# A change to a kernel

A Trainium2 kernel in Tile. Each change is traced through the code before it is run; then its result is given, and at the end why.

## The inputs

The reference program's inputs, by name, type and shape:

~~~text
x: float32 [3327, 512]
adj: int32 [3327, 3327]
L0_gnn_W: float32 [512, 512]
L0_gnn_a: float32 [128]
L0_gnn_gamma: float32 [512]
L0_gnn_beta: float32 [512]
L1_gnn_W_self: float32 [512, 512]
L1_gnn_b_self: float32 [512]
L1_gnn_W_nb: float32 [512, 512]
L1_gnn_b_nb: float32 [512]
L1_gnn_W_comb: float32 [1024, 512]
L1_gnn_b_comb: float32 [512]
L2_gnn_W: float32 [8, 512, 64]
L2_gnn_a1: float32 [8, 64]
L2_gnn_a2: float32 [8, 64]
L3_gnn_W: float32 [8, 512, 64]
L3_gnn_a: float32 [8, 128]
~~~

## The kernel

This version passes the check below. Parts that the changes do not touch are left out, as marked.

~~~python
from contextlib import ExitStack
from itertools import chain, zip_longest
import concourse.bass as bass
import concourse.tile as tile
from concourse import mybir
from concourse.masks import make_identity
from concourse._compat import with_exitstack
F32 = mybir.dt.float32
BF16 = mybir.dt.bfloat16
F32R = mybir.dt.float32r
I32 = mybir.dt.int32
I8 = mybir.dt.int8
# ... lines 13 to 19 left out
PSUM = bass.MemoryType.PSUM
DRAM = bass.MemoryType.DRAM
P = 128
H = 8
F = 64
D = H * F
KC = D // P
BANK = 512
# ... lines 28 to 32 left out
RANGE = 7
GB = 64
# ... lines 35 to 46 left out
HALF = 64
BATCH = 4
WB = 16
NSHIFT = 8
LNB = 5
ROW = H * (F + 1) + H
UNIT = 3
SLOTS = 2
# ... lines 55 to 59 left out
SMALL = 53.0
# ... lines 61 to 63 left out
def general(ctx: ExitStack, tc: tile.TileContext, t: dict, out: bass.AP):
    nc = tc.nc
    N = out.shape[0]
    NP = t["x"].shape[0]
# ... lines 68 to 93 left out
    with tc.tile_pool(name="setup", bufs=2) as sp, tc.tile_pool(name="setup1", bufs=1) as s1, tc.tile_pool(
# ... lines 95 to 123 left out
    def normed(pool, xin, c):
# ... lines 125 to 130 left out
        rs = pool.tile([P, 1], F32, name="ln_rs", tag="ln_rs", bufs=3)
# ... lines 132 to 135 left out
    def gat(layer, xin, W, a_i, a_j, finish):
        with ExitStack() as lx:
            keep = lx.enter_context(tc.tile_pool(name=f"keep{layer}", bufs=1))
            ldram = lx.enter_context(tc.tile_pool(name=f"ldram{layer}", bufs=1, space=DRAM))
# ... lines 140 to 156 left out
            with tc.tile_pool(name=f"proj{layer}", bufs=1) as pp, tc.tile_pool(
                name=f"proj_ps{layer}", bufs=2, space=PSUM
            ) as pps:
                Wt = pp.tile([P, KC, D], F32, name="Wt")
                nc.sync.dma_start(Wt, W.rearrange("(kc p) o -> p kc o", p=P))
                WA = pp.tile([P, KC, 2 * H], F32, name="WA")
                for k, a in enumerate((a_i, a_j)):
                    ab = pp.tile([P, D], F32, name="a_bc", tag="a_bc", bufs=2)
# ... lines 165 to 190 left out
            with tc.tile_pool(name=f"mx{layer}", bufs=2) as mp, tc.tile_pool(
# ... lines 192 to 223 left out
            with tc.tile_pool(name=f"att{layer}", bufs=2) as ap, tc.tile_pool(
                name=f"acc_ps{layer}", bufs=2, space=PSUM
            ) as aps, tc.tile_pool(name=f"ot_ps{layer}", bufs=2, space=PSUM) as ops:
                for r0, nb in ranges:
# ... lines 228 to 230 left out
                    hp = ap.tile([P, RANGE, D], F32, name="hp", tag="hp", bufs=1)
# ... lines 232 to 272 left out
    def elu_into(xin, dst):
        def finish(r0, nb, hp, pool):
            for b in range(nb):
                c = r0 + b
                k = used(c) if dst is out else P
                xr = pool.tile([P, D], F32, name="fin_x", tag="fin_x")
                nc.sync.dma_start(xr, xin[c * P : (c + 1) * P, :])
                ng = pool.tile([P, D], F32, name="fin_e", tag="fin_e")
                nc.vector.tensor_scalar_min(ng, hp[:, b, :], 0.0)
                nc.scalar.activation(ng, ng, AF.Exp)
                nc.vector.tensor_scalar_add(ng, ng, -1.0)
                nc.vector.scalar_tensor_tensor(ng, hp[:, b, :], 0.0, ng, ALU.max, ALU.add)
                nc.vector.tensor_tensor(xr, xr, ng, ALU.add)
                nc.sync.dma_start(dst[c * P : c * P + k, :], xr[:k, :])
# ... lines 287 to 293 left out
    with tc.tile_pool(name="bn", bufs=1) as bp, tc.tile_pool(name="bn_ps", bufs=1, space=PSUM) as bps:
# ... lines 295 to 297 left out
        gam = bp.tile([P, D], F32, name="gam")
        nc.sync.dma_start(gam, t["L0_gnn_gamma"].partition_broadcast(P))
        bet = bp.tile([P, D], F32, name="bet")
# ... lines 301 to 325 left out
    G = 2
    GW = G * P
    JH = 2
    with ExitStack() as sx:
        hh_pool = sx.enter_context(tc.tile_pool(name="sage_h", bufs=1))
        hh = hh_pool.tile([P, NB, D], F32, name="sage_h")
        with tc.tile_pool(name="sage_ln", bufs=1) as lp:
# ... lines 333 to 415 left out
class Products:
    def __init__(self, tc, t, pool, wp):
        self.nc, self.t, self.wp = tc.nc, t, wp
        self.WA = []
        for l in range(3):
            WA = pool.tile([P, KC, 2 * H], F32, name=f"WA{l}")
            self.WA.append(WA)
        self.ok = pool.tile([1, 1], I32, name="ok")
        nc = self.nc
        hi = wp.tile([P, KC, H], I32, name="wa_hi")
        nc.gpsimd.iota(hi, pattern=[[P, KC], [-F, H]], base=0, channel_multiplier=1)
        self.own = wp.tile([P, KC, H], F32, name="wa_own")
        lt = wp.tile([P, KC, H], F32, name="wa_lt")
        nc.vector.tensor_scalar(self.own, hi, 0.0, None, ALU.is_ge)
        nc.vector.tensor_scalar(lt, hi, float(F), None, ALU.is_lt)
        nc.vector.tensor_tensor(self.own, self.own, lt, ALU.mult)
    def layer(self, l, wps, tag):
        nc, wp, t = self.nc, self.wp, self.t
# ... lines 434 to 437 left out
        ab = wp.tile([P, KC, 2, H], F32, name="wa_ab", tag="wa_ab", bufs=2)
# ... lines 439 to 451 left out
    def bound(self, wps, tag):
        nc, wp = self.nc, self.wp
# ... lines 454 to 474 left out
class Lists:
    def __init__(self, NP):
        self.G = NP // GB
        assert len(PLAN) == self.G
        PG = P // GB
        self.first, self.n, self.at, self.nm = [], 0, [], 0
        for g, (dense, mixed, pure) in enumerate(PLAN):
            self.first.append(self.n)
            self.n += mixed + pure
            self.at.append(self.nm)
            self.nm += dense + mixed + pure
        self.runs = []
        for g, (_, mixed, pure) in enumerate(PLAN):
            cap = mixed + pure
            if self.runs and self.runs[-1][2] == cap:
                self.runs[-1][1] += 1
            else:
                self.runs.append([g, 1, cap])
        NB = NP // P
        self.order = []
        for k in range((NB - 1) // 2):
            self.order += [k, NB - 2 - k]
        if (NB - 1) % 2:
            self.order.append((NB - 1) // 2)
        self.order.append(NB - 1)
        self.edge, used = {}, [0] * PG
        for b in self.order:
            for u in range(PG):
                g = b * PG + u
                self.edge[g] = used[u]
                used[u] += PLAN[g][2]
        self.used, self.ne = used, max(used)
# ... lines 507 to 550 left out
class Projection:
    def __init__(self, tc, cs, N, wl, xin, W, WA, table, r_dram, r3, pool, psum, hb=2):
        self.__dict__.update(locals())
        nc = tc.nc
        self.Wt = pool.tile([P, KC, D], F32, name="fWt")
        nc.sync.dma_start(self.Wt, W.rearrange("(kc p) o -> p kc o", p=P))
        self.NB = xin.shape[0] // P
        self.hs = pool.tile([P, self.NB, KC], F32, name="hs")
    def stats(self, q):
        nc, pp, k = self.tc.nc, self.pool, q % LNB
# ... lines 561 to 576 left out
    def norms(self):
        nc = self.tc.nc
        if self.step is not None:
            c0, n, mv, xs, step = self.step
# ... lines 581 to 589 left out
        self.step, self.have, self.turns, self.hT, self.wh, self.row, self.r = None, {}, 0, {}, {}, {}, {}
# ... lines 591 to 594 left out
    def first(self):
        nc, pp, p = self.tc.nc, self.pool, self.turns
        if 0 <= p - 3 < self.NB:
            c = p - 3
            row, wh = self.row[c], self.wh.pop(c)
# ... lines 600 to 603 left out
            nc.sync.dma_start(self.table[c * P : (c + 1) * P, :ROW], self.row.pop(c).bitcast(I32))
            self.r[c] = self.r[c]()
        self.norms()
        if 0 <= p - 1 < self.NB:
            c = p - 1
            tp = self.psum.tile([P, KC, P], F32, name="h_ps", tag="h_ps", bufs=self.hb)
# ... lines 610 to 615 left out
            del self.have[c]
    def second(self):
        nc, pp, pps, p, WA, wl = self.tc.nc, self.pool, self.psum, self.turns, self.WA, self.wl
        self.turns += 1
        if p < self.NB:
            xt, rs, ng = self.have[p]
            nc.scalar.activation(xt, xt, AF.Identity, scale=rs, bias=ng)
        if 0 <= p - 3 < self.NB:
            c = p - 3
            tr = pps.tile([2 * H, P], F32, name="tr_ps", tag="sd_ps", bufs=2)
            rs, last = self.r.pop(c)
            nc.tensor.transpose(tr, rs, self.cs["ident"])
            last()
            rr = pp.tile([2 * H, P], F32, name="r_row", tag="r_row", bufs=2)
            nc.scalar.copy(rr, tr)
            n = P // GB
            nc.sync.dma_start(
                self.r_dram[c * n : (c + 1) * n, :, :, :].rearrange("g t h i -> (t h) g i"),
                rr.rearrange("h (g i) -> h g i", i=GB),
            )
        if 0 <= p - 2 < self.NB:
            c = p - 2
            hT = self.hT.pop(c)
            self.mean(c, hT)
            sd = pps.tile([P, 2 * H], F32, name="sd_ps", tag="sd_ps", bufs=2)
            for kc in range(KC):
                nc.tensor.matmul(sd, hT[:, kc, :], WA[wl][:, kc, :], start=(kc == 0), stop=(kc == KC - 1))
            wh = pps.tile([P, D], F32, name="wh_ps", tag="wh_ps", bufs=2)
# ... lines 644 to 650 left out
            sf = pp.tile([P, H], F32, name="s_col", tag="s_col", bufs=2)
            nc.vector.tensor_scalar(sf, sd[:, :H], -SMALL, SMALL, ALU.max, ALU.min)
            self.wh[c], self.row[c], self.r[c] = wh, row, halves(nc, pp, self.cs, sf, self.r3[:, c, :])
        self.stats(p + LNB)
    def mean(self, c, hT):
        nc, pp = self.tc.nc, self.pool
        if c == self.NB - 1:
            hm = pp.tile([P, KC, 1], F32, name="hm")
            nc.vector.tensor_reduce(hm[:, :, 0], self.hs.rearrange("p c k -> p k c"), AX.X, ALU.add)
            k = self.N - c * P
            nc.vector.tensor_scalar_mul(hT[:, :, k : k + 1], hm, 1.0 / self.N)
def rsqrt(nc, pool, cs, v, scale=1.0, bufs=3):
# ... lines 663 to 667 left out
    def step():
        h = pool.tile([P, n], F32, name="rs_h", tag=f"rs_h{n}", bufs=bufs)
        nc.vector.tensor_scalar(h, v, -0.5 * scale, -0.5 * EPS, ALU.mult, ALU.add)
        if n == 1:
            nc.vector.tensor_scalar(g, y, y, h, ALU.mult, ALU.mult)
        else:
            nc.vector.tensor_tensor(g, y, y, ALU.mult)
            nc.vector.tensor_tensor(g, g, h, ALU.mult)
        nc.vector.scalar_tensor_tensor(y, g, 1.5, y, ALU.add, ALU.mult)
        return y
    return step
def halves(nc, pool, cs, sf, r3):
    rf = pool.tile([P, H], F32, name="r_full", tag="r_full", bufs=2)
    rs = pool.tile([P, 2, H], F32, name="r_half", tag="r_half", bufs=2)
    rd = pool.tile([P, H], F32, name="r_rest", tag="r_rest", bufs=2)
    nc.scalar.activation(rf, sf, AF.Exp, scale=0.8, bias=cs["down"])
    nc.scalar.copy(rs.bitcast(F32R)[:, 0, :], rf)
    nc.scalar.copy(r3[:, 0:H], rf)
    def other():
        nc.vector.tensor_tensor(rs.bitcast(F32R)[:, 1, :], rf, rs[:, 0, :], ALU.subtract)
        nc.vector.tensor_tensor(rd, rf, r3[:, 0:H], ALU.subtract)
        nc.scalar.copy(r3[:, H : 2 * H], rd)
        return rs.rearrange("p t h -> p (t h)"), last
    def last():
# ... lines 692 to 698 stand in the diff
            self.ab = pool.tile([P, 2, D], F32, name=f"ab{wl}")
            for k, a in enumerate(ab):
                nc.sync.dma_start(self.ab[:, k, :], a.partition_broadcast(P))
        self.NB = table.shape[0] // P
        self.Wt = pool.tile([P, KC, D], F32, name=f"fWt{wl}")
        nc.sync.dma_start(self.Wt, W.rearrange("(kc p) o -> p kc o", p=P))
        self.hs = pool.tile([P, self.NB, KC], F32, name=f"hs{wl}")
        self.early, self.ready, self.spare, self.taken, self.gone = [], [], None, {}, []
    def begin(self, c, xt):
        self.early.append((self.norm_by_columns if self.spare is not None or self.ab is not None else self.norm)(c, xt))
    def busy(self):
        return self.early or self.ready
    def hurry(self, spare):
        self.spare = spare
    def bank(self, shape, name, k):
        if self.spare is not None:
            return self.spare[k][: shape[0], : shape[1]]
        return self.psum.tile(shape, F32, name=name, tag="p_ps", bufs=self.pb)
    def tick(self):
        if self.spare is not None:
            for g in self.ready[:2]:
                if next(g) is None:
# ... lines 721 to 729 stand in the diff
                    self.gone.append(g)
            while self.gone:
                g = self.gone.pop()
                self.ready.remove(g)
# ... lines 734 to 743 stand in the diff
            if hx is not None:
                self.early.remove(g)
                self.ready.append((self.rest if self.ab is None else self.rest_by_rows)(*hx))
    def drain(self):
        while self.early or self.ready:
            self.tick()
    mean = Projection.mean
    def norm_by_columns(self, c, xt):
        nc, pp, cs = self.tc.nc, self.pool, self.cs
# ... lines 753 to 756 left out
        step = rsqrt(nc, pp, cs, mv[:, 1:2])
        yield
        y = step()
# ... lines 760 to 763 left out
        yield c, hx
    def norm(self, c, xt):
        nc, pp, cs = self.tc.nc, self.pool, self.cs
# ... lines 767 to 771 left out
        step = rsqrt(nc, pp, cs, st[:, 2:3], 1.0 / D)
        yield
        yield
        y = step()
        if c == self.NB - 1:
            nc.vector.tensor_tensor(y, y, cs["real"], ALU.mult)
        yield
# ... lines 779 to 781 left out
        yield c, hx
    def rest_by_rows(self, c, hx):
        nc, pp = self.tc.nc, self.pool
        tp = self.psum.tile([P, KC, P], F32, name="p_ps", tag="p_ps", bufs=self.pb)
# ... lines 786 to 790 left out
        yield True
        self.mean(c, hT)
        wh = self.psum.tile([P, D], F32, name="p_wh", tag="p_ps", bufs=self.pb)
        for kc in range(KC):
            nc.tensor.matmul(wh, hT[:, kc, :], self.Wt[:, kc, :], start=(kc == 0), stop=(kc == KC - 1))
        yield True
        pr = pp.tile([P, 2, D], F32, name="sd_pr", tag="sd_pr", bufs=1)
        nc.vector.tensor_tensor(pr, wh.unsqueeze(1).to_broadcast([P, 2, D]), self.ab, ALU.mult)
        sd = pp.tile([P, 2 * H], F32, name="sd_col", tag="sd_col", bufs=2)
        nc.vector.tensor_reduce(sd, pr.rearrange("p k (h f) -> p (k h) f", f=F), AX.X, ALU.add)
        sf = pp.tile([P, H], F32, name="s_col", tag="s_col", bufs=2)
        nc.vector.tensor_scalar(sf, sd[:, :H], -SMALL, SMALL, ALU.max, ALU.min)
# ... lines 803 to 807 left out
        rs = halves(nc, pp, self.cs, sf, self.r3[:, c, :])
        yield True
# ... lines 810 to 812 left out
        nc.sync.dma_start(self.table[c * P : (c + 1) * P, :ROW], row.bitcast(I32))
        rs, last = rs()
        yield True
        last()
        tr = self.psum.tile([2 * H, P], F32, name="p_tr", tag="p_ps", bufs=self.pb)
        nc.tensor.transpose(tr, rs, self.cs["ident"])
        rr = pp.tile([2 * H, P], F32, name="r_row", tag="r_row", bufs=2)
        nc.scalar.copy(rr, tr)
        n = P // GB
        nc.sync.dma_start(
            self.r_dram[c * n : (c + 1) * n, :, :, :].rearrange("g t h i -> (t h) g i"),
            rr.rearrange("h (g i) -> h g i", i=GB),
        )
        yield None
    def rest(self, c, hx):
        nc, pp, WA, wl = self.tc.nc, self.pool, self.WA, self.wl
        tp = self.psum.tile([P, KC, P], F32, name="p_ps", tag="p_ps", bufs=self.pb)
# ... lines 830 to 834 left out
        yield True
        self.mean(c, hT)
        sd = self.bank([P, BANK], "p_sd", 0)
        for kc in range(KC):
            nc.tensor.matmul(sd[:, : 2 * H], hT[:, kc, :], WA[wl][:, kc, :], start=(kc == 0), stop=(kc == KC - 1))
        row = pp.tile([P, ROW], F32, name="v_row", tag="v_row", bufs=2)
        V = row[:, : H * (F + 1)].rearrange("p (h f) -> p h f", f=F + 1)
        d = sd[:, H : 2 * H]
        nc.scalar.activation(V[:, :, F : F + 1], d.rearrange("p (h o) -> p h o", o=1), AF.Exp)
        nc.scalar.activation(row[:, H * (F + 1) :], d, AF.Exp, scale=-0.8, bias=self.cs["down"])
# ... lines 845 to 856 stand in the diff
            )
        else:
# ... lines 859 to 869 stand in the diff
        n = P // GB
        nc.sync.dma_start(
            self.r_dram[c * n : (c + 1) * n, :, :, :].rearrange("g t h i -> (t h) g i"),
            rr.rearrange("h (g i) -> h g i", i=GB),
        )
        yield None
@with_exitstack
def lists(ctx, tc, t, ls, cs, N, prods, table, proj, idx, rdeg):
    nc = tc.nc
    NP = t["adj"].shape[0]
    NB = NP // P
    G, NCH = ls.G, ls.n
    rows = 2 * HALF
    bits = (NP - 1).bit_length()
    WO = max(m + p for _, m, p in PLAN) * P
    NT = -(-NCH // P)
    NW = P // WB
    PG = P // GB
    ident = cs["ident"]
    dram = ctx.enter_context(tc.tile_pool(name="lists_dram", bufs=1, space=DRAM))
    la = dram.tile([NT * P, P], F32, name="list_a")
    lb = dram.tile([NT * P, P], F32, name="list_b")
    with tc.tile_pool(name="lset", bufs=1) as lp:
        rev = lp.tile([P, P], F32, name="rev")
        ri = lp.tile([P, P], I32, name="rev_i")
# ... lines 895 to 907 left out
        wi = lp.tile([P, NW], I32, name="wsel_i")
        wsel = lp.tile([P, NW + PG], BF16, name="wsel")
# ... lines 910 to 919 left out
        for u in range(PG):
            nc.vector.memset(wsel[u * GB : (u + 1) * GB, NW + u : NW + u + 1], 1.0)
# ... lines 922 to 926 left out
        before = lp.tile([P, P], BF16, name="before")
# ... lines 928 to 943 left out
        with tc.tile_pool(name="lset0", bufs=1) as ap, tc.tile_pool(
            name="lset_ps", bufs=2, space=PSUM
        ) as lps, tc.manual_schedule(engines={ET.PE, ET.DVE, ET.Activation}):
# ... lines 947 to 950 left out
            def compare(c):
                if c < NB:
                    a = ap.tile([P, NP], I32, name="adj_i", tag="adj_i", bufs=3)
# ... lines 954 to 963 left out
            def alone(c):
                nc.vector.tensor_scalar(masks[c][:, N : N + 1], rdeg[:, c : c + 1], 0.0, None, ALU.is_equal)
# ... lines 966 to 979 left out
            def closing():
# ... lines 981 to 1000 left out
                for b in range(bits):
                    s, last = 1 << b, b == bits - 1
# ... lines 1003 to 1051 left out
        for i, (dst, p0, rows_) in enumerate(((la, 0, ra), (lb, HALF, rb))):
            eng = (nc.sync, nc.gpsimd)[i]
            for g0, ng, cap in ls.runs:
                f = ls.first[g0]
                eng.dma_start(
                    dst[f : f + ng * cap, :].rearrange("(g k) e -> g (k e)", k=cap),
                    shift[p0 + g0 : p0 + g0 + ng, : cap * P],
                )
            if NT * P > NCH:
                eng.dma_start(dst[NCH:, :], zero[: NT * P - NCH, :])
            for q in range(NT):
                eng.dma_start(rows_[:, q, :], dst[q * P : (q + 1) * P, :])
        with tc.tile_pool(name="lset2_ps", bufs=1, space=PSUM) as lps:
# ... lines 1065 to 1074 left out
            pb = lps.tile([P, BANK], F32, name="pb", tag="pb")
            nc.tensor.matmul(pb[:, : NT * P], rev, tb, start=True, stop=False)
            for q in range(NT):
                nc.tensor.matmul(pb[:, q * P : (q + 1) * P], ra[:, q, :], ident, start=False, stop=(q == NT - 1))
            nc.vector.tensor_copy(slots, pb[:, : NT * P])
# ... lines 1080 to 1084 left out
            hp_ = lps.tile([1, 2, HALF], F32, name="none_ps", tag="pa")
            nc.tensor.matmul(
                hp_.rearrange("p c g -> p (c g)"),
# ... lines 1088 to 1093 left out
            nc.vector.tensor_copy(hr, hp_)
            nc.vector.tensor_tensor(hr[:, 0, :G], hr[:, 0, :G], hr[:, 1, :G], ALU.add)
            capr = lp.tile([1, 2, G], F32, name="cap_row")
            for g, (_, mixed, pure) in enumerate(PLAN):
                for k, n in enumerate((mixed + pure, mixed)):
                    if g == 0 or PLAN[g][1:] != PLAN[g - 1][1:]:
                        e = next((j for j in range(g, G) if PLAN[j][1:] != PLAN[g][1:]), G)
# ... lines 1101 to 1106 left out
            fit = lp.tile([1, 1], I32, name="fit")
# ... lines 1108 to 1110 left out
def sparse(ctx: ExitStack, tc: tile.TileContext, t: dict, out: bass.AP, WA, ls, cs, idx, rdeg, first):
    nc = tc.nc
    N = out.shape[0]
    NP = t["x"].shape[0]
    NB = NP // P
    PG = P // GB
    def used(c):
        return min(P, N - c * P)
    dram = ctx.enter_context(tc.tile_pool(name="fdram", bufs=1, space=DRAM))
# ... lines 1120 to 1122 left out
    keep = ctx.enter_context(tc.tile_pool(name="fkeep", bufs=1))
    ones = cs["ones"]
    eps_t = cs["eps"]
    mask = keep.tile([P, ls.nm, GB], U8, name="mask")
    edges_dram = dram.tile([P, ls.ne, P], BF16, name="edges_dram")
    def take(dst, src, rows):
        n = sum(d for _, d, _ in rows)
        if n:
            c = rows[0][2]
            nc.sync.dma_start(dst[:, :n, :], src[c * P : (c + n) * P, :].rearrange("(k p) w -> p k w", p=P))
        for i, (_, _, k) in enumerate(rows[n:]):
            gather(dst[:, n + i, :], src, k)
    def gather(dst, src, k):
        nc.gpsimd.indirect_dma_start(
            out=dst, out_offset=None, in_=src[:, :], in_offset=bass.IndirectOffsetOnAxis(ap=idx[:, k : k + 1], axis=0)
        )
    def attend(layer, table, r_dram, r3, finish, tick=lambda: None, home=None, beside=None, edges=None):
        width = table.shape[1]
        groups = [b * PG + u for b in ls.order for u in range(PG)]
        units = []
        for j, g in enumerate(groups):
            mine = ls.units(g)
            spread_at = sum(not e for e, _, _ in mine) - 1
            units += [(j, g, e, rows, s0, i == 0, i == len(mine) - 1, i == spread_at) for i, (e, rows, s0) in enumerate(mine)]
        hq = H // PG
        sw = hq * (F + 1)
        with tc.tile_pool(name=f"fatt{layer}", bufs=2) as ap, tc.tile_pool(
# ... lines 1150 to 1156 stand in the diff
                    nc.sync.dma_start(rr, r_dram[groups[j], :, :, :].rearrange("t h i -> t (h i)"))
                    rrs[j] = rr
            def spread(j):
                if j < len(groups):
# ... lines 1161 to 1175 stand in the diff
                if over:
# ... lines 1177 to 1182 stand in the diff
                            hp[o0 : o0 + GB, :].rearrange("p (q v f) -> p q v f", v=PG, f=F)[:, :, v, :],
                            sm[mine, :, 0:F],
# ... lines 1185 to 1209 stand in the diff
                    if next(e, 0) == 0:
                        ends.remove(e)
                tick()
            def load(i):
# ... lines 1214 to 1220 stand in the diff
                    take(gi, table, rows)
            def bits(i):
                if layer == 0 and i < len(units):
                    _, g, _, rows, _, _, _, _ = units[i]
                    n, nw = len(rows), GB // WB
                    on = ap.tile([P, UNIT, nw, WB], U16, name="on", tag="on")
                    nc.vector.tensor_tensor(
# ... lines 1228 to 1233 left out
            def masks(i, on):
                if i < len(units):
                    _, _, e, rows, _, _, _, _ = units[i]
                    n, m0 = len(rows), rows[0][0]
                    mk = mask[:, m0 : m0 + n, :]
                    if e:
                        so = ones_of[i] = ap.tile([P, UNIT, GB], F32, name="ones_of", tag="ones_of", bufs=5)
# ... lines 1241 to 1245 left out
                    elif layer == 0:
                        nc.scalar.activation(mk, on, AF.Sign)
            def turned(i):
                if layer == 0 and i < len(units) and units[i][2]:
                    _, g, _, rows, _, _, _, _ = units[i]
                    u = g % PG
                    mine = slice(u * GB, (u + 1) * GB)
                    st = st_of[i] = aps.tile([P, UNIT, P], F32, name="st_ps", tag="st_ps", bufs=1)
                    for k in range(len(rows)):
                        nc.tensor.matmul(st[mine, k, :], ones_of[i][:, k, :], cs["ident"], start=True, stop=True)
            def kept(i):
                if layer == 0 and i < len(units) and units[i][2]:
                    _, g, _, rows, s0, _, _, _ = units[i]
                    u, n = g % PG, len(rows)
                    mine = slice(u * GB, (u + 1) * GB)
                    to = ap.tile([P, UNIT, P], BF16, name="edges", tag="edges", bufs=3)
                    nc.scalar.copy(to[mine, :n, :], st_of[i][mine, :n, :])
                    nc.sync.dma_start(edges_dram[mine, s0 : s0 + n, :], to[mine, :n, :])
                    st_of[i] = to[mine, :n, :]
            def pick(i):
                if i < len(units) and units[i][2]:
                    _, g, _, rows, s0, _, _, _ = units[i]
# ... lines 1268 to 1274 stand in the diff
                if i < len(units) and units[i][2]:
                    n, re = len(units[i][3]), found.pop(i)
                    mx = aps.tile([P, SLOTS, H, GB], F32, name="w_of", tag="mx", bufs=1)
                    w = w_of[i] = mx[:, 0, :UNIT, :H]
                    nc.vector.tensor_reduce(w[:, :n], re[:, :n].rearrange("p k (t h) -> p k h t", h=H), AX.X, ALU.add)
            for j in range(2):
                fetch(j)
# ... lines 1282 to 1284 left out
            lead = [(ahead + 1 if layer == 0 else 2) if u[2] else 1 for u in units]
            def due(i):
                return [k for k in range(max(i + 1, 0), i + ahead + 2) if k < len(units) and k - lead[k] == i]
# ... lines 1288 to 1292 left out
            def parts(i):
                if layer == 2 and i < EPARTS:
                    for u in range(PG):
                        mine = slice(u * GB, (u + 1) * GB)
# ... lines 1297 to 1299 left out
            for i in range(-1 - ahead, 0):
# ... lines 1301 to 1303 left out
                if i + ahead >= 0:
                    pick(i + ahead)
                for k in due(i):
                    turned(k)
            for i, (j, g, e, rows, s0, begins, stops, last_slots) in enumerate(units):
                n, m0 = len(rows), rows[0][0]
                gt = loaded.pop(i).bitcast(F32)
# ... lines 1311 to 1313 left out
                if e:
                    w = w_of.pop(i)
                    nc.vector.tensor_tensor(w[:, :n], w[:, :n], T, ALU.max)
                    vw = ap.tile([P, UNIT, H, F + 1], F32, name="vw", tag="vw", bufs=2 if layer == 0 else 3)
# ... lines 1318 to 1324 left out
                else:
                    mk = mask[:, m0 : m0 + n, :]
                    full = [P, n, H, GB]
                    mx = aps.tile([P, SLOTS, H, GB], F32, name="mx", tag="mx", bufs=1)
                    nc.vector.tensor_tensor(
                        mx[:, :n], rbs[j].unsqueeze(1).to_broadcast(full), T.unsqueeze(3).to_broadcast(full), ALU.max
                    )
                    wt = ap.tile([P, SLOTS, H, GB], F32, name="wgt", tag="wgt", bufs=2 if layer == 0 else 3)
                    nc.vector.tensor_tensor(wt[:, :n], mx[:, :n], mk.unsqueeze(2).to_broadcast(full), ALU.mult)
                summed(i + 1)
                early(i)
                if begins:
                    fetch(j + 2)
                    acc = aps.tile([P, BANK], F32, name="facc", tag="acc")
                    accs[g] = acc
                def others():
                    pick(i + ahead)
                    if last_slots:
                        spread(j + 1)
                for k in range(n):
# ... lines 1345 to 1347 left out
                    if e:
                        by = vw[:, k].rearrange("p (q v) x -> p v q x", v=PG)
                        for v in range(PG):
                            nc.tensor.matmul(
                                accs[g][v * GB : (v + 1) * GB, :sw].rearrange("p (q x) -> p q x", x=F + 1),
# ... lines 1353 to 1358 left out
                    for q in range(hq):
                        for v in range(PG):
                            h = q * PG + v
                            nc.tensor.matmul(
                                accs[g][v * GB : (v + 1) * GB, q * (F + 1) : (q + 1) * (F + 1)],
# ... lines 1364 to 1370 left out
                ones_of.pop(i, None)
                for k in due(i):
                    turned(k)
                later()
                if stops:
                    ends.append(ending(g))
            over.append(True)
            if beside is not None:
                mx = aps.tile([P, SLOTS, BANK], F32, name="mx", tag="mx", bufs=1)
                rb = aps.tile([P, BANK], F32, name="r_bc", tag="r_bc", bufs=1)
# ... lines 1381 to 1403 stand in the diff
            then(c, xr)
        return finish
    wx_dram = dram.tile([2, KC, P, D], F32, name="wx_dram")
    h_dram = dram.tile([NP, D], F32, name="h_dram")
    with ExitStack() as mx:
# ... lines 1409 to 1421 stand in the diff
                Wc = work[:, : KC * D].rearrange("p (k o) -> p k o", o=D)
                nc.sync.dma_start(Wc, t["L1_gnn_W_comb"][k * D : (k + 1) * D, :].rearrange("(kc p) o -> p kc o", p=P))
                bcol = wp.tile([P, KC, 1], F32, name="b_col", tag="b_col", bufs=1)
                nc.sync.dma_start(bcol[:, :, 0], t[bn])
                yield
                b_bc = spot[0].rearrange("p (k o) -> p k o", o=P)
                nc.scalar.copy(b_bc, bcol.to_broadcast([P, KC, P]))
                ps = wps.tile([P, D], F32, name="fb_ps", tag="beside", bufs=1)
                for kc in range(KC):
                    nc.tensor.matmul(ps, b_bc[:, kc, :], Wc[:, kc, :], start=(kc == 0), stop=(kc == KC - 1))
                    yield
                nc.vector.tensor_tensor(bias, bias, ps, ALU.add)
                for fc in range(KC):
                    WT = spot[1 + fc % 2].rearrange("p (k o) -> p k o", o=P)
                    nc.sync.dma_start(WT, t[wn][fc, :, :, :])
                    yield
                    ps = wps.tile([P, D], F32, name="fwx_ps", tag="beside", bufs=1)
                    for kc in range(KC):
                        nc.tensor.matmul(ps, WT[:, kc, :], Wc[:, kc, :], start=(kc == 0), stop=(kc == KC - 1))
                        yield
                    nc.scalar.copy(spot[3], ps)
                    nc.sync.dma_start(wx_dram[k, fc, :, :], spot[3])
            w2 = wp.tile([P, 2, KC, D], F32, name="fWx", tag="wx")
# ... lines 1445 to 1447 left out
            lo, hi = slice(0, GB), slice(GB, P)
            def taken(dst, src, scale):
                for part in (lo, hi):
                    nc.scalar.mul(dst[part, :], ps[src, :], scale)
            made, squared = [], []
            n = m = v = w = 0
            while w < NB:
                n += 1
                if squared and squared[0][0] < n:
                    _, d = squared.pop(0)
# ... lines 1458 to 1460 left out
                elif m < len(whole):
                    k = used(whole[m])
                    nc.tensor.matmul(ps[lo, :], ones[:k, lo], y[:k, whole[m], :], start=(m in (0, NSHIFT)), stop=(m in (NSHIFT - 1, NB - 1)))
                    m += 1
                    if m == NSHIFT:
                        taken(shift, lo, 1.0 / (NSHIFT * P))
                if made and made[0][0] < n - 1:
                    _, d = made.pop(0)
# ... lines 1469 to 1475 stand in the diff
                yield
            taken(mean, lo, 1.0 / N)
# ... lines 1478 to 1484 stand in the diff
        shift = mid.tile([P, D], F32, name="bn_shift")
        mean = mid.tile([P, D], F32, name="bn_mean")
        Wxs = []
# ... lines 1488 to 1495 stand in the diff
            for _ in bg:
                pass
        Wx = Wxs[0]
        gp = mx.enter_context(tc.tile_pool(name="fsage", bufs=2))
# ... lines 1500 to 1510 stand in the diff
                yy = y[:, c : c + 2, :]
                nc.vector.tensor_tensor(yy, yy, gam.unsqueeze(1).to_broadcast(two), ALU.mult)
                nc.vector.tensor_tensor(yy, yy, bet.unsqueeze(1).to_broadcast(two), ALU.add)
                nc.vector.scalar_tensor_tensor(xr, yy, 0.0, xr, ALU.max, ALU.add)
                nc.sync.dma_start(x1[c * P : (c + 2) * P, :].rearrange("(k p) o -> p k o", p=P), xr)
                mv = bp.tile([P, 2, nc.vector.BN_AGGR_DIM], F32, name="ln_mv", tag="ln_mv", bufs=3)
                for i in range(2):
                    st = bp.tile([P, nc.vector.BN_STATS_DIM], F32, name="ln_st", tag="ln_st", bufs=3)
                    nc.vector.bn_stats(st, xr[:, i, :])
                    nc.vector.bn_aggr(mv[:, i, :], st)
                r = rsqrt(nc, bp, cs, mv[:, :, 1:2].rearrange("p k o -> p (k o)"))()
                if c + 2 == NB:
                    nc.vector.tensor_tensor(r[:, 1:2], r[:, 1:2], cs["real"], ALU.mult)
                ng = bp.tile([P, 2, 1], F32, name="ln_ng", tag="ln_ng", bufs=3)
# ... lines 1525 to 1528 left out
            def own(c):
# ... lines 1530 to 1532 left out
                hT = bp.tile([P, KC, P], F32, name="hT", tag="hT", bufs=2)
                nc.scalar.copy(hT, tp)
                ps = gps.tile([P, D], F32, name="s_ps", tag="sage_acc")
                for kc in range(KC):
                    nc.tensor.matmul(ps, hT[:, kc, :], Wx[:, 0, kc, :], start=(kc == 0), stop=(kc == KC - 1))
                nc.vector.tensor_tensor(y[:, c, :], ps, bias, ALU.add)
            for c in range(0, NB, 2):
                normed(c)
                for i in range(2):
                    if c:
# ... lines 1543 to 1549 stand in the diff
            nc.scalar.mul(ag, acc, rdeg[:, b : b + 1])
            yield
            tp = gps.tile([P, KC, P], F32, name="a_ps", tag="a_ps")
            for kc in range(KC):
                nc.tensor.transpose(tp[:, kc, :], ag[:, kc * P : (kc + 1) * P], cs["ident"])
            aT = gp.tile([P, KC, P], F32, name="aT", tag="aT")
            nc.scalar.copy(aT, tp)
            yield
            ps = sps.tile([P, D], F32, name="n_ps", tag="n_ps")
            for kc in range(KC):
                nc.tensor.matmul(ps, aT[:, kc, :], Wx[:, 1, kc, :], start=(kc == 0), stop=(kc == KC - 1))
            xr = gp.tile([P, D], F32, name="fsage_x", tag="sage_x", bufs=3)
            nc.sync.dma_start(xr, x1[b * P : (b + 1) * P, :])
            yield
            o = gp.tile([P, D], F32, name="s_o", tag="s_o", bufs=3)
            nc.vector.tensor_tensor(o, ps, y[:, b, :], ALU.add)
            nc.vector.scalar_tensor_tensor(o, o, 0.0, xr, ALU.max, ALU.add)
            nc.sync.dma_start(x2[b * P : (b + 1) * P, :], o)
            proj.begin(b, o)
        def tick():
            for e in list(ends):
                if next(e, 0) == 0:
                    ends.remove(e)
            proj.tick()
# ... lines 1574 to 1577 left out
        for b in ls.order:
            ps = list(zip_longest(*(batches(b * PG + u) for u in range(PG))))
            parts += [(b, p, i == 0, i == len(ps) - 1) for i, p in enumerate(ps)]
        loaded = {}
        def load(i):
# ... lines 1583 to 1585 left out
            for u, rows in enumerate(parts[i][1]):
                if rows is not None:
                    n, m0 = len(rows), rows[0][0]
                    zt = gp.tile([P, SUNIT, D], F32, name="z_rows", tag="z_rows", bufs=SROWS)
                    mf = gp.tile([P, SUNIT, GB], F32, name="z_mask", tag="z_mask", bufs=SROWS)
# ... lines 1591 to 1597 left out
        for i, (b, _, begins, stops) in enumerate(parts):
# ... lines 1599 to 1602 left out
            for r, u, k, m, z in loaded.pop(i):
                g = b * PG + u
                f, l = k == ls.at[g], k == ls.at[g] + sum(PLAN[g]) - 1
                nc.tensor.matmul(acc[u * GB : (u + 1) * GB, :], m, z, start=f, stop=l)
            if stops:
                ends.append(ending(b, acc))
        while ends:
            tick()
        proj.drain()
    epool = ctx.enter_context(tc.tile_pool(name="fedges", bufs=1))
# ... lines 1613 to 1619 stand in the diff
    with ExitStack() as ctx:
        tc.nc.scalar.preload_act_table_set("natural_log_exp_and_others")
        N, NP = out.shape[0], t["x"].shape[0]
        ls = Lists(NP)
        cs = constants(ctx, tc, N)
        kp = ctx.enter_context(tc.tile_pool(name="first", bufs=1))
        ldram = ctx.enter_context(tc.tile_pool(name="first_dram", bufs=1, space=DRAM))
        table = ldram.tile([NP, ROW + NP // WB // 2], I32, name="table0")
        r_dram = ldram.tile([ls.G, 2, H, GB], F32, name="r_dram0")
        idx = kp.tile([P, ls.n], I32, name="idx")
        rdeg = kp.tile([P, NP // P], F32, name="rdeg")
        r3 = kp.tile([P, NP // P, 3 * H], BF16, name="r_three0")
        with tc.tile_pool(name="wa1", bufs=1) as wp:
            prods = Products(tc, t, kp, wp)
            WA, ok = prods.WA, prods.ok
            with tc.tile_pool(name="fproj0", bufs=1) as pp, tc.tile_pool(name="fproj_ps0", bufs=1, space=PSUM) as pps:
                p = Projection(tc, cs, N, 0, t["x"], t["L0_gnn_W"], WA, table, r_dram, r3, pp, pps, hb=1)
                lists(tc, t, ls, cs, N, prods, table, p, idx, rdeg)
        small = tc.nc.values_load(ok[0:1, 0:1], min_val=0, max_val=1, skip_runtime_bounds_check_because="a product of comparisons, 0 or 1")
        with tc.If(small > 0) as branch:
            sparse(tc, t, out, WA, ls, cs, idx, rdeg, (table, r_dram, r3))
        with branch.Else():
            general(tc, t, out)
def kernel(**inputs):
# ... lines 1644 to 1661 left out
    laid = {
# ... lines 1663 to 1672 left out
        "L2_gnn_W": np.ascontiguousarray(given["L2_gnn_W"].transpose(1, 0, 2)).reshape(D, D),
        "L2_gnn_a1": by_head(given["L2_gnn_a1"]),
        "L2_gnn_a2": by_head(given["L2_gnn_a2"]),
        "L3_gnn_W": np.ascontiguousarray(given["L3_gnn_W"].transpose(1, 0, 2)).reshape(D, D),
# ... lines 1677 to 1682 left out
    for k in (
        "L0_gnn_gamma",
        "L0_gnn_beta",
# ... lines 1686 to 1703 left out
~~~

## The check

Each version is built for the chip and then run in the instruction-level simulator with its race detector on. The run must end, and the outputs must be finite and agree with the reference within bounds. A version can fail by a data race, a semaphore race, a deadlock, NaN or inf, wrong values, a read of memory that it has not written, or a refusal by the build. The simulator fills memory that was never written with NaN and refuses most reads of bytes that still belong to an earlier tile. Tile gives a tile its slot at its first write; tiles of one tag take their slots in the order in which the code first writes them, while other ready work may be reordered; a deadlock over slots is found when the kernel is built. The race detector takes semaphore waits and drains, with what follows from them, as order. Queue order serves between TensorE's matmuls and transposes, except in the row-tile case below; on another engine it does not order a compute instruction's write after an earlier compute instruction's read, whatever the distance. It also counts as data races, when nothing orders them, two engines on one PSUM bank and 32-partition quadrant, reads included; two matmuls from different row tiles of one tiling mode into one bank and quadrant; and two Pool instructions in which different Q7 cores both read or both write the same 16 partitions, the cores being counted from each operand's start partition. A wait on an engine's compute instruction covers its earlier compute instructions. Most reads of SBUF or PSUM bytes last written under another tensor's name are refused, padding included.

## Change 1, to the kernel above

~~~diff
--- before.py
+++ after.py
@@ -692,7 +692,7 @@
         nc.vector.tensor_tensor(r3[:, 2 * H : 3 * H], rd, r3[:, H : 2 * H], ALU.subtract)
     return other
 class Following:
-    def __init__(self, tc, cs, N, wl, W, WA, table, r_dram, r3, pool, psum, pb=1, ab=None):
+    def __init__(self, tc, cs, N, wl, W, WA, table, r_dram, r3, pool, psum, pb, lag, ab=None):
         self.__dict__.update(locals())
         nc = tc.nc
         if ab is not None:
@@ -721,9 +721,9 @@
                     self.ready.remove(g)
             self.step()
             return
-        if self.pb > 2:
+        if self.lag:
             for n, g in enumerate(self.ready[:2]):
-                if n and self.taken[id(self.ready[0])] < 2:
+                if n and self.taken[id(self.ready[0])] < self.lag:
                     break
                 self.taken[id(g)] = self.taken.get(id(g), 0) + 1
                 if next(g) is None:
@@ -734,10 +734,6 @@
                 del self.taken[id(g)]
             self.step()
             return
-        for _ in range(min(2, len(self.ready))):
-            while self.ready and next(self.ready[0]) is None:
-                self.ready.pop(0)
-        self.step()
     def step(self):
         for g in list(self.early):
             hx = next(g)
@@ -845,12 +841,11 @@
         sf = pp.tile([P, H], F32, name="s_col", tag="s_col", bufs=2)
         nc.scalar.copy(sf, sd[:, :H])
         yield True
-        nc.vector.tensor_scalar(sf, sf, -SMALL, SMALL, ALU.max, ALU.min)
         wh = self.bank([P, D], "p_wh", 1)
         for kc in range(KC):
             nc.tensor.matmul(wh, hT[:, kc, :], self.Wt[:, kc, :], start=(kc == 0), stop=(kc == KC - 1))
         yield True
-        rs = halves(nc, pp, self.cs, sf, self.r3[:, c, :])
+        nc.vector.tensor_scalar(sf, sf, -SMALL, SMALL, ALU.max, ALU.min)
         if self.spare is not None:
             nc.vector.tensor_tensor(
                 V[:, :, 0:F], wh.rearrange("p (h f) -> p h f", f=F), V[:, :, F : F + 1].to_broadcast([P, H, F]), ALU.mult
@@ -859,11 +854,16 @@
             for h in range(H):
                 nc.scalar.mul(V[:, h, 0:F], wh[:, h * F : (h + 1) * F], V[:, h, F : F + 1])
         nc.sync.dma_start(self.table[c * P : (c + 1) * P, :ROW], row.bitcast(I32))
+        rs = halves(nc, pp, self.cs, sf, self.r3[:, c, :])
+        if self.spare is None:
+            yield True
+        yield True
+        rs, last = rs()
+        if self.spare is None:
+            yield True
         yield True
         tr = self.bank([2 * H, P], "p_tr", 2)
-        rs, last = rs()
         nc.tensor.transpose(tr, rs, self.cs["ident"])
-        yield True
         last()
         rr = pp.tile([2 * H, P], F32, name="r_row", tag="r_row", bufs=2)
         nc.scalar.copy(rr, tr)
@@ -1150,7 +1150,7 @@
             name=f"facc_ps{layer}", bufs=2, space=PSUM
         ) as aps, tc.manual_schedule(engines={ET.PE, ET.DVE, ET.Activation}):
             loaded, ones_of, st_of, found, w_of, rrs, rbs, accs, ends, over = {}, {}, {}, {}, {}, {}, {}, {}, [], []
-            ahead = 2 if layer == 0 else 3
+            ahead = 2
             def fetch(j):
                 if j < len(groups):
                     rr = ap.tile([2, H * GB], F32, name="r_two", tag="r_two", bufs=2)
@@ -1161,15 +1161,16 @@
                     rb = aps.tile([P, H * GB], F32, name="r_bc", tag="r_bc", bufs=1)
                     nc.tensor.matmul(rb, ones[0:2, :].bitcast(F32R), rrs.pop(j).bitcast(F32R), start=True, stop=True)
                     rbs[j] = rb.rearrange("p (h i) -> p h i", i=GB)
-            def ending(g, hps={}):
+            def ending(g, hps={}, made={}):
                 b, u = divmod(g, PG)
-                if u == 0:
-                    hps[b] = home[:, b, :] if home is not None else None
-                    if home is None:
-                        hp_ = ap.tile([P, D], F32, name="fhp", tag="hp", bufs=3)
-                        hps[b] = hp_
-                hp, o0 = hps[b], u * GB
-                fin = finish(b, hp, ap)
+                o0 = u * GB
+                fin = finish(b, lambda: hps.pop(b), ap)
+                def place():
+                    if b not in hps and home is None:
+                        hp_ = hps[b] = ap.tile([P, D], F32, name="fhp", tag="hp", bufs=3)
+                    elif b not in hps:
+                        hps[b] = home[:, b, :]
+                    return hps[b]
                 if u == PG - 1:
                     next(fin)
                 yield
@@ -1177,6 +1178,7 @@
                     sm = accs.pop(g)[:, :sw].rearrange("p (q x) -> p q x", x=F + 1)
                     rd = ap.tile([P, hq, 1], F32, name="rd", tag="rd", bufs=4)
                     nc.vector.reciprocal(rd, sm[:, :, F : F + 1])
+                    hp = place()
                     for v in range(PG):
                         mine = slice(v * GB, (v + 1) * GB)
                         nc.vector.tensor_tensor(
@@ -1185,25 +1187,30 @@
                             rd[mine].to_broadcast([GB, hq, F]),
                             ALU.mult,
                         )
+                    made[b] = made.get(b, 0) + 1
                     if u == PG - 1:
-                        del hps[b]
+                        while made[b] < PG:
+                            yield
                         yield from fin
                     return
                 sm = ap.tile([P, sw], F32, name="sums", tag="sums", bufs=4)
                 nc.scalar.copy(sm, accs.pop(g)[:, :sw])
                 sm = sm.rearrange("p (q x) -> p q x", x=F + 1)
                 yield
+                if layer == 2:
+                    yield
                 rd = ap.tile([P, hq, 1], F32, name="rd", tag="rd", bufs=4)
                 nc.vector.reciprocal(rd, sm[:, :, F : F + 1])
                 yield
+                hp = place()
                 for v in range(PG):
                     mine = slice(v * GB, (v + 1) * GB)
                     for q in range(hq):
                         h = q * PG + v
                         nc.scalar.mul(hp[o0 : o0 + GB, h * F : (h + 1) * F], sm[mine, q, 0:F], rd[mine, q, :])
+                made[b] = made.get(b, 0) + 1
                 yield
                 if u == PG - 1:
-                    del hps[b]
                     yield from fin
             def later():
                 for e in list(ends):
@@ -1214,7 +1221,7 @@
                 if i < len(units):
                     _, _, e, rows, _, _, _, _ = units[i]
                     if e:
-                        gi = ap.tile([P, UNIT, width], I32, name="rows_e", tag="rows_e", bufs=4 if layer == 0 else 6)
+                        gi = ap.tile([P, UNIT, width], I32, name="rows_e", tag="rows_e", bufs=5 if layer == 0 else 6)
                     else:
                         gi = ap.tile([P, SLOTS, width], I32, name="rows_s", tag="rows_s", bufs=4 if layer == 0 else 5)
                     loaded[i] = gi
@@ -1268,7 +1275,7 @@
                     b, u = divmod(g, PG)
                     mine = slice(u * GB, (u + 1) * GB)
                     st = st_of.pop(i) if layer == 0 else edges[mine, s0 : s0 + len(rows), :]
-                    re = found[i] = aps.tile([P, UNIT, 3 * H], F32, name="r_of", tag="r_of", bufs=ahead - 1)
+                    re = found[i] = aps.tile([P, UNIT, 3 * H], F32, name="r_of", tag="r_of", bufs=1)
                     for k in range(len(rows)):
                         nc.tensor.matmul(re[:, k, :], st[:, k, :], r3[mine, b, :], start=True, stop=True)
             def summed(i):
@@ -1381,23 +1388,26 @@
                 beside.hurry((mx[:, 0, :], mx[:, 1, :], rb))
             while ends or (beside is not None and beside.busy()):
                 later()
-    def following(lx, layer, wl, W, pb=1, ab=None):
+    def following(lx, layer, wl, W, pb, lag, ab=None):
         table = dram.tile([NP, ROW], I32, name=f"table{layer}")
         r_dram = dram.tile([ls.G, 2, H, GB], F32, name=f"r_dram{layer}")
         r3 = keep.tile([P, NB, 3 * H], BF16, name=f"r_three{layer}")
         pp = lx.enter_context(tc.tile_pool(name=f"fproj{layer}", bufs=1))
         pps = lx.enter_context(tc.tile_pool(name=f"fproj_ps{layer}", bufs=1, space=PSUM))
-        return Following(tc, cs, N, wl, W, WA, table, r_dram, r3, pp, pps, pb, ab)
+        return Following(tc, cs, N, wl, W, WA, table, r_dram, r3, pp, pps, pb, lag, ab)
     def elu_into(xin, dst, then=lambda c, xt: None):
-        def finish(c, hp, pool):
+        def finish(c, taken, pool):
             k = used(c) if dst is out else P
             xr = pool.tile([P, D], F32, name="fin_x", tag="fin_x", bufs=4)
             nc.sync.dma_start(xr, xin[c * P : (c + 1) * P, :])
             ex = pool.tile([P, D], F32, name="fin_e", tag="fin_e", bufs=2)
             yield
+            hp = taken()
             nc.scalar.activation(ex, hp, AF.Exp)
             nc.scalar.activation(xr, xr, AF.Identity, bias=cs["less"])
             yield
+            if dst is not out:
+                yield
             nc.vector.scalar_tensor_tensor(xr, hp, 0.0, xr, ALU.max, ALU.add)
             nc.vector.scalar_tensor_tensor(xr, ex, 1.0, xr, ALU.min, ALU.add)
             nc.sync.dma_start(dst[c * P : c * P + k, :], xr[:k, :])
@@ -1409,13 +1419,9 @@
         mid = mx.enter_context(tc.tile_pool(name="fmid", bufs=1))
         y = mid.tile([P, NB, D], F32, name="bn_y")
         bias = mid.tile([P, D], F32, name="sage_b")
-        gam = mid.tile([P, D], F32, name="gam")
-        bet = mid.tile([P, D], F32, name="bet")
         whole = []
         def beside(wp, wps):
             nc.sync.dma_start(bias, t["L1_gnn_b_comb"].partition_broadcast(P))
-            nc.sync.dma_start(gam, t["L0_gnn_gamma"].partition_broadcast(P))
-            nc.sync.dma_start(bet, t["L0_gnn_beta"].partition_broadcast(P))
             work = wp.tile([P, 2 * KC * D], F32, name="fmake", tag="wx")
             spot = [work[:, KC * D + k * D : KC * D + (k + 1) * D] for k in range(4)]
             for k, (wn, bn) in enumerate((("L1_WsT", "L1_bs"), ("L1_WnT", "L1_bn"))):
@@ -1469,7 +1475,7 @@
                     nc.scalar.activation(d, d, AF.Square)
                     squared.append((n, d))
                 if m >= NSHIFT and v < m and v < w + 4:
-                    d = wp.tile([P, D], F32, name="bn_d", tag="bn_d", bufs=4)
+                    d = wp.tile([P, D], F32, name="bn_d", tag="bn_d", bufs=3)
                     nc.gpsimd.tensor_tensor(d, y[:, whole[v], :], shift, ALU.subtract)
                     made.append((n, d))
                     v += 1
@@ -1478,7 +1484,7 @@
             nc.vector.scalar_tensor_tensor(mean, shift, float(NSHIFT * P) / N, mean, ALU.mult, ALU.add)
             nc.vector.tensor_tensor(shift, mean, shift, ALU.subtract)
             nc.vector.tensor_tensor(shift, shift, shift, ALU.mult)
-            d = wp.tile([P, D], F32, name="bn_d", tag="bn_d", bufs=4)
+            d = wp.tile([P, D], F32, name="bn_d", tag="bn_d", bufs=3)
             taken(d, hi, 1.0 / N)
             nc.vector.tensor_tensor(var, d, shift, ALU.subtract)
         var = mid.tile([P, D], F32, name="bn_var")
@@ -1488,8 +1494,9 @@
         wp = mx.enter_context(tc.tile_pool(name="beside", bufs=1))
         with tc.tile_pool(name="beside_ps", bufs=1, space=PSUM) as wps:
             bg = beside(wp, wps)
-            def done(c, hp, pool):
+            def done(c, taken, pool):
                 yield
+                taken()
                 whole.append(c)
                 yield
             attend(0, *first, done, lambda: next(bg, None), y)
@@ -1500,11 +1507,14 @@
         gps = mx.enter_context(tc.tile_pool(name="fsage_ps", bufs=2, space=PSUM))
         sps = mx.enter_context(tc.tile_pool(name="fsage_n", bufs=1, space=PSUM))
         two = [P, 2, D]
-        with tc.tile_pool(name="fbn", bufs=1) as bp:
+        with tc.tile_pool(name="fln", bufs=1) as bp:
+            gam = bp.tile([P, D], F32, name="gam")
+            bet = bp.tile([P, D], F32, name="bet")
+            nc.sync.dma_start(gam, t["L0_gnn_gamma"].partition_broadcast(P))
+            nc.sync.dma_start(bet, t["L0_gnn_beta"].partition_broadcast(P))
             nc.vector.tensor_tensor(gam, gam, rsqrt(nc, bp, cs, var, bufs=1)(), ALU.mult)
             nc.vector.tensor_tensor(mean, mean, gam, ALU.mult)
             nc.vector.tensor_tensor(bet, bet, mean, ALU.subtract)
-        with tc.tile_pool(name="fln", bufs=1) as bp:
             def normed(c):
                 xr = bp.tile(two, F32, name="bn_x", tag="bn_x", bufs=3)
                 nc.sync.dma_start(xr, t["x"][c * P : (c + 2) * P, :].rearrange("(k p) o -> p k o", p=P))
@@ -1543,7 +1553,7 @@
                         own(c - 2 + i)
             for i in range(2):
                 own(NB - 2 + i)
-        proj = following(mx, 2, 1, t["L2_gnn_W"], 3, (t["L2_gnn_a1"], t["L2_gnn_a2"]))
+        proj = following(mx, 2, 1, t["L2_gnn_W"], 3, 2, (t["L2_gnn_a1"], t["L2_gnn_a2"]))
         ends = []
         def ending(b, acc):
             ag = gp.tile([P, D], F32, name="s_ag", tag="s_ag")
@@ -1613,7 +1623,7 @@
     edges = epool.tile([P, ls.ne, P], BF16, name="edges")
     with ExitStack() as l3:
         at2 = proj
-        proj = following(l3, 3, 2, t["L3_gnn_W"])
+        proj = following(l3, 3, 2, t["L3_gnn_W"], 2, 5)
         attend(2, at2.table, at2.r_dram, at2.r3, elu_into(x2, x3, proj.begin), proj.tick, beside=proj, edges=edges)
     attend(3, proj.table, proj.r_dram, proj.r3, elu_into(x3, out), edges=edges)
 def gnn_stack(tc: tile.TileContext, t: dict, out: bass.AP):
~~~

### Trace

1. Diff in order.
 - `Following.__init__`: `pb, lag` become required.
 - `tick`: gate on `self.lag`, last branch gone.
 - `rest`: clamp of `sf`, `halves`, `rs()` and `tr` move; tags `s_col`, `r_full`, `r_half`, `r_rest`, `p_ps`.
 - `attend`: `ahead = 2`, `r_of` bufs 1, `rows_e` bufs 5 in layer 0.
 - `ending`: `hp` made in `place()`, `made` counter, an extra yield in layer 2.
 - `following` gets `pb, lag`; `finish` and `done` get `taken`.
 - `gam`, `bet` move to pool `fln`; `fbn` is merged into it. `bn_d` 4 to 3.
 - Calls: `3, 2, (a1, a2)` and `2, 5`.

2. Arguments. `Following(..., pp, pps, pb, lag, ab)` matches the signature. Both `following` calls give a lag of 2 or 5, so `if self.lag` is always taken and the removed fallback is unreachable. `self.__dict__.update(locals())` stores `lag`, which shadows no method. Layer 2's old threshold `< 2` equals lag 2.

3. PSUM banks. Layer 2 attend: `r_bc` 512 fp32 = 1, `mx` 2x512 = 2, `r_of` 1, `acc` 2: six, plus `p_ps` 2 = 8 of 8. Before it was seven plus one. Layer 0: 1+2+1+2 plus `st_ps` 1 plus `beside` 1 = 8, unaltered. The sum fits exactly.

4. Can two interleaved `rest` generators jam on two `p_ps` slots? `tp` opens, and its reader, the copy to `hT`, lies in lines 830-834 left out; the `sd` matmul needs `hT`, so `tp` closes before. `sd` is read by two `Exp` calls and `nc.scalar.copy(sf, sd...)` before the yield. `wh` opens, and the `nc.scalar.mul` loop reads it after the next yield. `tr` opens and is read by `nc.scalar.copy(rr, tr)` with no yield between. Each generator holds at most one bank, and `ready[:2]` runs two. A new write therefore comes in program order after the reads that free its slot, so the PE order set by `manual_schedule` has no cycle here.

5. Two-slot tags of `halves` with lag 5. A's steps, if the `tp` copy has its own step: 1 `tp`, 2 `hT`, 3 `sd`, 4 `wh`, 5 `halves`, 6 empty, 7 `rs()`, 8 empty, 9 `tr` and `last`. B takes its first step in the tick in which A reaches 5, so A at 9 meets B at 5. Two `r_full`, `r_half` and `r_rest` are live; A's reads at 9 come first in the tick. A third generator starts only after A is removed. `s_col` lives from 3 to 5, so it closes sooner.

6. Values in `rest`: `sf` is copied by ACT, clamped on DVE, then read by `halves`; the clamp still precedes the read. `last()` is taken from `rs, last = rs()` and writes `r3[:, 2H:3H]` after `rd` and `r3[:, H:2H]` exist. All three parts of `r3` are written under the same name.

7. Spare mode: can two generators overwrite `spare[1]` between write and read? It needs both on the same step. Before `hurry`, A leads B by four; skipping the extra yields shrinks A at 8, B at 4 to a gap of two, never zero. When A ends, B has already moved in the same tick, so C trails B. Equal steps need two generators appended by one `step()` with `ready` empty, as when two blocks finish together.

8. Size of that chance. A normal layer-2 ending calls `then` on its eighth `next`; the ending after `over` does so on its fourth, if it need not wait for `made`. They coincide if the last block has exactly four units and its ending need not wait for `made`. `PLAN` is not printed, so this cannot be decided; a two-group block of four units would be a very thin one. It stays a residual risk.

9. `ending`: does `taken()` pop `hps[b]` before both halves wrote? On the normal path group u=0 enters `ends` earlier and has the same stages, so its muls precede. On the short path `while made[b] < PG: yield` waits for the other half. `place()` builds one tile per block whichever group arrives first, and both write disjoint 64-row halves. `hps` and `made` are defaults of a function defined inside `attend`, hence fresh per layer. In layer 0 `done` calls `taken()` before `whole.append(c)`. This holds.

10. `sums` now lives from stage 2 to 5 in layer 2; older endings run first in `later`, so four slots suffice even at one unit per group. `fin_x` keeps four slots and lives two steps longer; a block with at least four units still reads the oldest before the fifth write, roughly, since norm's hidden stages are not printed.

11. `ahead = 2` in layers 2 and 3. In iteration i, `summed(i + 1)` reads `r_of` before `pick(i + 2)` writes it, so one slot is enough. `lead` is 2 for edge units, and `due(i)` spans i+1 to i+3, so k = i+2 is found. Successive picks may use row tiles 0-63 and 64-127 into the one bank: the later one waits for the DVE reduce, which waited for the earlier matmuls. That wait settles the row-tile rule the Trainium skill gives in its page on PSUM, that software must order such writes. Prologue lines 1301-1303 and the calls of `parts` are left out.

12. `bn_d` with three slots. `d` made at pass n is squared at n+2 (`made[0][0] < n - 1`), summed by PE at n+3 (`squared[0][0] < n`), and that stands above the new `d` of n+3. Live: n+1, n+2, n+3. Three is exact. The last `d` is written in both halves by `taken(d, hi, ...)`.

13. `gam` and `bet` are filled by DMA in `fln` before the first multiply, and all printed readers stand inside that `with`. `rs_h{n}` keeps n = 512 and n = 2 apart; the other tags of `rsqrt` are in left-out lines. Space: layer 0 loses 4096 for `gam`/`bet` and 2048 for `bn_d`, and gains one `rows_e`, 3 x (528 + NP/32) x 4, which is 6336 plus 3NP/8 bytes: a small net growth, with a total that cannot be formed. `fln` gains about 10 KiB where `mid` drops 4; `fproj2`, opened once `fln` closes, holds at least `Wt` 8 KiB, `ab` 4 KiB and `sd_pr` 4 KiB there.

14. Weighing: no certain fault was met. The riskiest new access is the read of `hp` through `taken()`, closed by `while made[b] < PG: yield`; next is the sharing of `p_ps`, closed by one open bank per generator. Left over are SBUF space and the coincidence of step 8. The forecast is a pass.

Verdict before the run: it passes the check (chance of passing: 75 in 100).

### Result

The version passed the check. It also gave the right result on a Trainium2 chip.

## Why change 1 passed

A near version read memory that it had not written, or went out of bounds:

~~~text
RuntimeError: Attempt to read data for sbuf tensor fhp_20380 (id: 3317) accessed memory that's potentially conflicting with
  - fhp_19798 (line 1170, id: 3224)
~~~

From that version to this one:

~~~diff
--- before.py
+++ after.py
@@ -1162,5 +1162,5 @@
                     nc.tensor.matmul(rb, ones[0:2, :].bitcast(F32R), rrs.pop(j).bitcast(F32R), start=True, stop=True)
                     rbs[j] = rb.rearrange("p (h i) -> p h i", i=GB)
-            def ending(g, hps={}):
+            def ending(g, hps={}, made={}):
                 b, u = divmod(g, PG)
                 o0 = u * GB
@@ -1188,5 +1188,8 @@
                             ALU.mult,
                         )
+                    made[b] = made.get(b, 0) + 1
                     if u == PG - 1:
+                        while made[b] < PG:
+                            yield
                         yield from fin
                     return
@@ -1206,4 +1209,5 @@
                         h = q * PG + v
                         nc.scalar.mul(hp[o0 : o0 + GB, h * F : (h + 1) * F], sm[mine, q, 0:F], rd[mine, q, :])
+                made[b] = made.get(b, 0) + 1
                 yield
                 if u == PG - 1:
~~~

The place most likely to break was the short path in `ending`. A block's first group may pass `if over:` before `over.append(True)` and take the long path through `sums`; its second group can resume after it and go straight to `place()`. The new `if layer == 2: yield` puts the first group's `place()` at its fifth `next` there, where without that yield it would be the fourth.

By the printed `later()` calls, a last group of two units gives the first group its fourth `next`, only the reciprocal, in the pass where the second group takes its second. Without the wait, `yield from fin` then runs `hp = taken()` and `AF.Exp` over the whole tile while 64 rows are unwritten.

`while made[b] < PG: yield` holds `fin` until both groups have emitted their writes; Tile then orders the read after them. The rule comes from the message and the check: most reads of bytes of a reused slot that still belong to an earlier tile are refused.

The near version lacks just the counter and this wait. Its message names a read of `fhp_20380` over bytes of `fhp_19798`, two tiles of the three-slot tag `hp`. That the two-unit case in layer 2 met it is likely; `PLAN` is not printed. The chip result of the near version is not run.

The trace in hindsight. The forecast was right. Step 9 decided it: "On the short path `while made[b] < PG: yield` waits for the other half" is the line the near version lacks. It did not trace how the second half can come to `place()` before the first: the layer-2 yield moves `place()` from the fourth `next` to the fifth.

Step 5 overcounts, without harm: by its own numbering `r_full` is last read at step 7 and `r_rest` is first written there, so with the second generator four steps behind, two of either are not live together.

Steps 4, 5, 8, 10, 11 and 13 leaned on left-out lines or on `PLAN`. The pass settles, for the sizes run, the space question of step 13 and the PSUM fit of step 3, eight banks of eight. Step 8's coincidence did no visible harm in this run; whether it arises is still not printed.

To carry over. When generators that fill parts of one tile can take a short or a long path, and a change adds a yield to the long one, count the steps of both and check that the reader of the whole tile waits for every part.
